# A change to a kernel

A Trainium2 kernel in raw Bass for eight cores. Each change is traced through the code before it is run; then its result is given, and at the end why.

## The inputs

From the reference program:

~~~python
kernel_name = 'mk_sandwich_d1_jaxref_2048_a8a6bc'
def setup_inputs(seed: int = 0):
    np.random.seed(seed)
    _w = jnp.asarray
    def _L0_attn_setup():
        import jax, jax.numpy as jnp
        import numpy as np
        HEADS = 16
        key = jax.random.key(seed)
        ks = jax.random.split(key, 5)
        B, T, D = (2, 2048, 2048)
        s = 0.02
        return {'x': jax.random.normal(ks[0], (B, T, D), dtype=jnp.float32), 'Wq': jax.random.normal(ks[1], (D, D), dtype=jnp.float32) * s, 'Wk': jax.random.normal(ks[2], (D, D), dtype=jnp.float32) * s, 'Wv': jax.random.normal(ks[3], (D, D), dtype=jnp.float32) * s, 'Wo': jax.random.normal(ks[4], (D, D), dtype=jnp.float32) * s}
    _L0_attn_in = _L0_attn_setup()
    def _L0_ffn_setup():
        import jax, jax.numpy as jnp
        import numpy as np
        HIDDEN = 2048
        INTER = 5632
        B, S = (2, 2048)
        def _ternary(key, shape):
            return jax.random.randint(key, shape, -1, 2).astype(jnp.float32)
        key = jax.random.key(seed)
        ks = jax.random.split(key, 7)
        x = jax.random.normal(ks[0], (B, S, HIDDEN), dtype=jnp.float32)
        gate_w = _ternary(ks[1], (INTER, HIDDEN))
        up_w = _ternary(ks[2], (INTER, HIDDEN))
        down_w = _ternary(ks[3], (HIDDEN, INTER))
        gate_s = jax.random.uniform(ks[4], (INTER,), minval=0.01, maxval=0.1, dtype=jnp.float32)
        up_s = jax.random.uniform(ks[5], (INTER,), minval=0.01, maxval=0.1, dtype=jnp.float32)
        down_s = jax.random.uniform(ks[6], (HIDDEN,), minval=0.01, maxval=0.1, dtype=jnp.float32)
        return {'x': x, 'gate_w': gate_w, 'up_w': up_w, 'down_w': down_w, 'gate_s': gate_s, 'up_s': up_s, 'down_s': down_s}
    _L0_ffn_in = _L0_ffn_setup()
    _d = {
        "L0_attn_x": _L0_attn_in["x"],
        "L0_attn_Wq": _L0_attn_in["Wq"],
        "L0_attn_Wk": _L0_attn_in["Wk"],
        "L0_attn_Wv": _L0_attn_in["Wv"],
        "L0_attn_Wo": _L0_attn_in["Wo"],
        "L0_ffn_gate_w": _L0_ffn_in["gate_w"],
        "L0_ffn_up_w": _L0_ffn_in["up_w"],
        "L0_ffn_down_w": _L0_ffn_in["down_w"],
        "L0_ffn_gate_s": _L0_ffn_in["gate_s"],
        "L0_ffn_up_s": _L0_ffn_in["up_s"],
        "L0_ffn_down_s": _L0_ffn_in["down_s"],
    }
    _x0 = _d["L0_attn_x"]
    _d["L0_attn_x"] = jax.random.normal(jax.random.fold_in(jax.random.key(seed), 1), (4, 4096, 2048), dtype=_x0.dtype)
    del _x0
    return _d
~~~

## The kernel

This version passes the check below. Parts that the changes do not touch are left out, as marked.

~~~python
import numpy as np
import concourse.bass as bass
import concourse.mybir as mybir
from concourse.bass_utils import run_bass_kernel_spmd
from contextlib import ExitStack
F32 = mybir.dt.float32
BF16 = mybir.dt.bfloat16
AF = mybir.ActivationFunctionType
ALU = mybir.AluOpType
D = 2048
T = 4096
H = 16
ND = 16
NI = 44
NIG = 11
# ... lines 16 to 19 left out
NA = 18
class Side:
    def __init__(self, k):
        self.k = k
        if k == 0:
# ... lines 25 to 42 stand in the diff
        self.t_own = 128 * self.n_own
        self.chunks = []
        for own, tiles in ((True, self.own), (False, [t for t in self.keys if t not in self.own])):
            for n in range(0, len(tiles), 4):
                self.chunks.append((own, n, tiles[n], len(tiles[n:n + 4])))
        self.col = {t0: (t0 - self.own[0]) for t0, n in self.blocks}
SIDES = (Side(0), Side(1))
NOUT = 128 * max(sd.n_own for sd in SIDES)
ENGS = ("sync", "tensor", "vector", "scalar", "gpsimd")
DMAQ = ("qc",) + tuple(f"qx{i}" for i in range(3)) + ("qw0", "qw1") \
    + ("qcd", "qs0", "qs1", "qs2", "qs3", "qk0", "qk1", "qv0", "qv1", "qwq0", "qwq1", "qcast") \
    + tuple(f"qwo{i}" for i in range(4)) + tuple(f"qr{i}" for i in range(3)) \
    + tuple(f"qy{i}" for i in range(3)) + ("qzs0", "qzs1", "qz0", "qz1") \
    + tuple(f"qg{i}" for i in range(3)) + tuple(f"qd{i}" for i in range(5)) \
    + ("qyl0", "qyl1", "qds", "qdr0", "qdr1") + tuple(f"qo{i}" for i in range(4)) + tuple(f"qf{i}" for i in range(4))
SEMS = ("pe", "dve", "act", "pool") + DMAQ
class Rec:
# ... lines 60 to 65 stand in the diff
            return
        sem, val = ev
        if val <= 0 or self.seen[eng].get(sem, 0) >= val:
            return
        self.seen[eng][sem] = val
        self.items[eng].append(("w", sem, val))
    def op(self, eng, fn, waits=(), inc=None):
        for ev in waits:
            self.wait(eng, ev)
        amt = 0
        if inc is not None:
            amt = 16 if inc in DMAQ else 1
            self.cnt[inc] += amt
        self.items[eng].append(("o", fn, inc, amt))
# ... lines 80 to 85 stand in the diff
    nc = bass.Bass("TRN2", target_bir_lowering=False)
    dts = {}
    for name, shape, dt, kind in [
        ("x", [T, D], F32, "ExternalInput"),
        ("wq", [H, 128, 16 * 128], F32, "ExternalInput"),
        ("wk", [4, 128, 16 * 512], F32, "ExternalInput"),
        ("wv", [4, 128, 16 * 512], F32, "ExternalInput"),
        ("wo", [D, D], F32, "ExternalInput"),
        ("gw", [NIG, 128, 16 * 512], F32, "ExternalInput"),
        ("uw", [NIG, 128, 16 * 512], F32, "ExternalInput"),
        ("dw", [4, 128, NI * 512], F32, "ExternalInput"),
        ("gs2", [128, NI], F32, "ExternalInput"),
        ("us2", [128, NI], F32, "ExternalInput"),
        ("dsb", [128, D], F32, "ExternalInput"),
        ("ident", [128, 128], F32, "ExternalInput"),
        ("ind", [64, NA], F32, "ExternalInput"),
        ("cnt", [128, 40], F32, "ExternalInput"),
        ("side", [1, 1], mybir.dt.int32, "ExternalInput"),
        ("out", [NOUT, D], F32, "ExternalOutput"),
        ("kscr", [H, 128, T], BF16, "Internal"),
        ("vscr", [H, 128, T], BF16, "Internal"),
        ("woc", [D, D], BF16, "Internal"),
        ("gwc", [NIG, 128, 16 * 512], BF16, "Internal"),
        ("uwc", [NIG, 128, 16 * 512], BF16, "Internal"),
        ("dwc", [4, 128, NI * 512], BF16, "Internal"),
        ("yscr", [NOUT // 128, 128, D], F32, "Internal"),
# ... lines 112 to 114 left out
    base = ((nc.sbuf_base + 63) // 64) * 64
    sh = Ctx
    off = base + 204800
    def small(name, shape, dt):
        nonlocal off
        n = shape[1] * (4 if dt == F32 else 2)
# ... lines 121 to 126 stand in the diff
    sh.c64 = small("c64", [64, 128], BF16)
    sh.ind = small("ind_sb", [64, NA], BF16)
    sh.cnt = small("cnt_sb", [128, 40], F32)
    sh.eps = small("eps", [128, 1], F32)
    sh.gs2 = small("gs2_sb", [128, NI], F32)
    sh.us2 = small("us2_sb", [128, NI], F32)
    sh.bna = [small(f"bna{i}", [128, 24], F32) for i in range(2)]
    sh.mva = [small(f"mva{i}", [128, 2], F32) for i in range(2)]
    sh.lva = [small(f"lva{i}", [128, 1], F32) for i in range(2)]
    sh.rsa = [small(f"rsa{i}", [128, 1], F32) for i in range(2)]
    sh.nma = [small(f"nma{i}", [128, 1], F32) for i in range(2)]
    sh.bnb = [small(f"bnb{i}", [128, 24], F32) for i in range(2)]
    sh.mvb = [small(f"mvb{i}", [128, 2], F32) for i in range(2)]
    sh.lvb = [small(f"lvb{i}", [128, 1], F32) for i in range(2)]
    sh.rsb = [small(f"rsb{i}", [128, 1], F32) for i in range(2)]
    sh.bn4 = small("bn4", [128, 96], F32)
    sh.mv4 = small("mv4", [128, 8], F32)
    sh.lv4 = small("lv4", [128, 4], F32)
    sh.rs4 = small("rs4", [128, 4], F32)
    sh.nms = small("nms", [128, 1], F32)
    sh.vs = small("vs", [64, D], BF16)
    assert off <= nc.sbuf_top, f"SBUF overflow: {off} > {nc.sbuf_top}"
    sh.ps = [nc.alloc_psum_tensor(f"ps{i}", [128, 1024], F32) for i in range(4)]
    progs = []
    for sd in SIDES:
        c = Ctx()
        c.nc, c.d, c.sd, c.r = nc, dts, sd, Rec()
        layout(c, base)
        phase_a(c)
# ... lines 156 to 158 left out
        progs.append(c)
    sems = {}
    with ExitStack() as stack:
        for name in SEMS:
# ... lines 163 to 170 stand in the diff
                            inst = it[1](E)
# ... lines 172 to 182 stand in the diff
            blk.vector(mk("vector"))
            blk.scalar(mk("scalar"))
            blk.gpsimd(mk("gpsimd"))
    return nc
def layout(c, base):
    nc, sd = c.nc, c.sd
    kk = sd.k
    def A(name, shape, dt, offset):
# ... lines 191 to 207 stand in the diff
        o_rz = o_pt + 2048 * sd.npt
        o_zad = o_xs + 16 * K
        o_wq = o_xn
        o_q = o_st
        c.xoth = A("xoth", [128, ND * 128 * NA], BF16, offset=2 * ND * sd.t_own)
    assert o_q + 4 * sd.t_own <= 200 * K
    c.xown = A("xown", [128, ND * sd.t_own], BF16, offset=0)
    c.wres = [A(f"wres{i}", [128, 16 * 512], BF16, offset=o_w + i * 16384) for i in range(2)]
    c.xst = [A(f"xst{i}", [128, D], F32, offset=o_xs + i * 8192) for i in range(3)]
    c.xn = [A(f"xn{i}", [128, D], BF16, offset=o_xn + i * 4096) for i in range(2)]
    o_sg = [o_st, o_st + 4096, o_xs + 16384, o_xs + 20480]
    c.stg = [A(f"stg{i}", [128, 4 * 512], BF16, offset=o_sg[i]) for i in range(4)]
    c.idf = A("idf", [128, 128], F32, offset=o_st)
    c.indf = A("indf", [64, NA], F32, offset=o_st + 512)
    if sd.tail:
        c.xsum = A("xsum", [128, D], F32, offset=o_pt)
        c.xhi = A("xhi", [128, D], BF16, offset=o_pt + 8192)
        c.xlo = A("xlo", [128, D], BF16, offset=o_pt + 12288)
        c.sbig = A("sbig", [128, 32 * 64], BF16, offset=o_pt + 16384)
    c.aall = A("aall", [128, H * sd.t_own], BF16, offset=o_aall)
    c.kh = [A(f"kh{i}", [128, TK], BF16, offset=o_kv[i]) for i in range(2)]
    c.vh = [A(f"vh{i}", [128, TK], BF16, offset=o_kv[i] + 2 * TK) for i in range(2)]
    c.pt = [A(f"pt{i}", [128, 1024], BF16, offset=o_pt + i * 2048) for i in range(sd.npt)]
    c.rz = A("rz", [128, 512], F32, offset=o_rz)
    c.zad = A("zad", [128, 1024], F32, offset=o_zad)
    c.zhi = A("zhi", [128, 512], BF16, offset=o_zad + 4096)
# ... lines 234 to 247 stand in the diff
    c.fall = A("fall", [128, 4 * D], F32, offset=o_oth)
    o_dp = [o_xn, o_xn + 4096, o_st, o_st + 4096, 61440]
    c.dp = [A(f"dp{i}", [128, 4 * 512], BF16, offset=o_dp[i]) for i in range(5)]
    c.dr = [A("dr0", [128, 8 * 2048], BF16, offset=o_w),
            A("dr1", [128, 3 * 2048], BF16, offset=o_oth + 32768)]
    o_yr = [45056, 45056 + 8192, o_oth + 32768 + 12288, o_oth + 32768 + 20480]
    c.yr = [A(f"yr{i}", [128, D], F32, offset=o_yr[i]) for i in range(4)]
    c.yl = [A(f"yl{i}", [128, 1024], F32, offset=o_xs + i * 4096) for i in range(2)]
    c.dsb = A("dsb_sb", [128, D], F32, offset=o_xs + 8192)
    c.sg = [A(f"sg{i}", [128, 512], F32, offset=o_xs + 16384 + i * 2048) for i in range(4)]
def bank(c, i):
    return c.ps[i // 2][:, (i % 2) * 512:(i % 2) * 512 + 512]
def dma(c, eng, sem, out_ap, in_ap, waits=()):
    return c.r.op(eng, lambda E: E.dma_start(out_ap, in_ap), waits=waits, inc=sem)
def mm(c, out, lhsT, rhs, start, stop, waits=(), inc=False):
    return c.r.op("tensor", lambda E: E.matmul(out, lhsT, rhs, start=start, stop=stop),
                  waits=waits, inc="pe" if inc else None)
def tp(c, out, in_, waits=(), inc=False):
    return c.r.op("tensor", lambda E: E.transpose(out, in_, c.idn[:]),
                  waits=waits, inc="pe" if inc else None)
def vop(c, name, *args, waits=(), **kw):
    return c.r.op("vector", lambda E: VEC[name](E, *args, **kw), waits=waits, inc="dve")
def sop(c, name, *args, waits=(), **kw):
    return c.r.op("scalar", lambda E: ACT[name](E, *args, **kw), waits=waits, inc="act")
def pop(c, name, *args, waits=(), **kw):
    return c.r.op("gpsimd", lambda E: VEC[name](E, *args, **kw), waits=waits, inc="pool")
VEC = {
# ... lines 275 to 281 left out
    "causal": lambda E, o, pat, fill: E.affine_select(o, o, pattern=pat, compare_op=ALU.is_ge,
                                                      fill=fill[0], base=0, channel_multiplier=-1),
# ... lines 284 to 292 left out
def cast_list(c):
    d = c.d
    todo = []
    for i in range(4):
        s = slice(i * 512, (i + 1) * 512)
        todo.append((d["woc"].ap()[s, :], d["wo"].ap()[s, :]))
    for g in range(NIG):
        for n in ("gw", "uw"):
            o = d[n + "c"].ap()[g].rearrange("p (a b) -> p a b", a=4)
            i = d[n].ap()[g].rearrange("p (a b) -> p a b", a=4)
            todo.append((o, i))
    for s in range(4):
        for hf in range(2):
            q = slice(hf * 11264, (hf + 1) * 11264)
            o = d["dwc"].ap()[s][:, q].rearrange("p (a b) -> p a b", a=11)
            i = d["dw"].ap()[s][:, q].rearrange("p (a b) -> p a b", a=11)
            todo.append((o, i))
    return todo
def next_cast(c, waits):
    if c.casts:
        o, i = c.casts.pop(0)
        c.ev_cast = dma(c, "gpsimd", "qcast", o, i, waits=waits)
def phase_a(c):
# ... lines 316 to 322 stand in the diff
    pop(c, "memset", c.c64[:], 64.0)
    pop(c, "memset", c.ebig[:], 0.0)
    e0 = r.mark("pool")
    pop(c, "memset", c.ebig[:, 31:32], 1.0, waits=[e0])
    ev_const = pop(c, "memset", c.ebig[:, 63:64], 1.0, waits=[e0])
    ev_w = {}
    ev_x = {}
# ... lines 330 to 336 stand in the diff
    ev_xl = {}
    load_x(0)
    load_x(1)
    load_x(2)
    dma(c, "scalar", "qc", c.idf[:], d["ident"].ap())
    ev_cf = dma(c, "scalar", "qc", c.indf[:], d["ind"].ap())
# ... lines 343 to 349 stand in the diff
        ev_zero = pop(c, "memset", c.sbig[:], 0.0)
    def stats(t):
        if t >= NT:
            return
        if t >= 3:
            load_x(t)
        if t == 3:
            ev_w["k0"] = dma(c, "gpsimd", "qw1", c.wres[1][:], d["wk"].ap()[0], waits=[ev_x[3]])
        b = t % 2
        for k in range(4):
            vop(c, "bn", c.bna[b][:, k * 6:(k + 1) * 6], c.xst[t % 3][:, k * 512:(k + 1) * 512],
                waits=[ev_x[t]])
# ... lines 362 to 365 left out
    def apply(t):
# ... lines 367 to 369 left out
        if t >= n_key:
# ... lines 371 to 373 left out
            ev_apply[t] = vop(c, "stt", c.xsum[:], c.xst[t % 3][:], c.rsa[b][:, 0:1], c.xsum[:],
# ... lines 375 to 403 left out
    def proj_tile(kind, g, cc, i, slot, who):
        own, t0, gt, nt = sd.chunks[cc]
# ... lines 406 to 410 left out
        W = nt * 128
# ... lines 412 to 426 left out
        if kind == "k":
            ev = evac(c, who, c.stg[slot][:, i * W:(i + 1) * W], bank(c, pb)[:, 0:W], w)
        else:
            sv = c.stg[slot][:, 0:4 * W].rearrange("p (h t) -> p h t", h=4)[:, :, i * 128:(i + 1) * 128]
            ev = evac(c, who, sv, bank(c, pb).rearrange("p (h t) -> p h t", h=4), w)
# ... lines 432 to 454 left out
    def proj_unit(kind, g, cc):
        slot = ct["unit"] % (2 if g == 0 else 4)
        ct["unit"] += 1
        own, t0, gt, nt = sd.chunks[cc]
        W = nt * 128
# ... lines 460 to 474 left out
    def tail_sum():
# ... lines 476 to 486 left out
        e = vop(c, "copy", B[:, NA, 0:16], o[:, 0:16], waits=[e, ev_zero])
        e = vop(c, "tt", B[:, NA, 16:32], o[:, 0:16], B[:, NA, 0:16], ALU.subtract, waits=[e])
        c.ev_lump = vop(c, "copy", B[:, NA + 32, :], B[:, NA, :], waits=[e])
# ... lines 490 to 516 left out
    ev_idn = vop(c, "copy", c.idn[:], c.idf[:], waits=[ev_cf])
    ev_ind = vop(c, "copy", c.ind[:], c.indf[:], waits=[ev_cf])
# ... lines 519 to 527 left out
    for g in range(1, 4):
        ev_w[f"v{g}"] = dma(c, "gpsimd", "qw0", c.wres[0][:], d["wv"].ap()[g], waits=[r.mark("pe")])
        for cc in range(nch - 2 if g == 1 else 0, nch):
            if g > 1 and cc % 2 == 1:
                next_cast(c, [r.mark("pe")])
# ... lines 533 to 538 stand in the diff
                next_cast(c, [r.mark("pe")])
            proj_unit("v", g, cc)
        vsum_out(g)
        c.ev_v3 = r.mark("pe")
# ... lines 543 to 547 left out
    c.ev_stores = list(ev_store)
    c.ev_pb = ev_pb
def block_units(t0, nt, npe):
    W = 128 * nt
    per = 1024 // W
    full = [[(u + n, 0, n * W, W) for n in range(per)] for u in range(0, t0 - t0 % per, per)]
    if nt == 4:
# ... lines 555 to 561 left out
    nd = len(full) - npe
# ... lines 563 to 567 left out
def phase_b(c):
    d, r, sd = c.d, c.r, c.sd
    TO = sd.t_own
    TK = 128 * len(sd.keys)
    NPT = sd.npt
    width = [128 * nt for t0, nt in sd.blocks]
    ev_kl, ev_vl, ev_wq = {}, {}, {}
    ev_head_end = {}
    def load_kv(h):
# ... lines 577 to 579 left out
        if h == 0:
            w += c.ev_ln1
        elif h == 1:
            w += [c.ev_v3]
        else:
            w += [ev_head_end[h - 2]]
        ev_kl[h] = dma(c, "sync", f"qk{s}", c.kh[s][:], d["kscr"].ap()[h][:, 0:TK], waits=w)
# ... lines 587 to 593 stand in the diff
    st = {"qbank": c.ev_vs}
    def q_ops(h):
        s = h % 2
        ops = []
        for q0 in range(0, TO, 512):
            for j in range(ND):
                def one(q0=q0, q1=min(q0 + 512, TO), j=j):
                    w = []
                    if j == 0:
                        w = [ev_wq[h], st["qbank"], c.ev_xown]
                    e = mm(c, bank(c, 7)[:, 0:q1 - q0], c.wqh[s][:, j * 128:(j + 1) * 128],
                           c.xown[:, j * TO + q0:j * TO + q1],
                           start=(j == 0), stop=(j == ND - 1), waits=w, inc=(j == ND - 1))
                    if j == ND - 1:
                        ev_qlast[h] = e
                        we = [e] + ([ev_head_end[h - 2]] if h >= 2 else c.ev_stores)
                        st["qbank"] = sop(c, "copy", c.qh[s][:, q0:q1],
                                          bank(c, 7)[:, 0:q1 - q0], waits=we)
                        ev_q[h] = st["qbank"]
                ops.append(one)
        return ops
# ... lines 615 to 622 stand in the diff
    steps = []
    for bi, (h, n) in enumerate(blocks):
        t0, nt = sd.blocks[n]
        us = block_units(t0, nt, sd.npe[t0])
        for k, u in enumerate(us):
            steps.append((bi, h, n, k, u, k == len(us) - 1))
    N = len(steps)
    per_head = N // H
    ev_qk, ev_exp, ev_sel, ev_pvm, ev_zac, ev_zmm = {}, {}, {}, {}, {}, {}
    ev_last_pv, ev_mul, ev_zlo, ev_zbc, ev_rz = {}, {}, {}, {}, {}
    ev_lnread = {}
    end_step = {}
    for s, (bi, h, n, k, u, last) in enumerate(steps):
        if last:
# ... lines 637 to 645 stand in the diff
        return c.ps[s % 2]
    def by_pe(s):
        return steps[s][4][3]
    def qk(s):
        bi, h, n, k, u, last = steps[s]
        K, Q = c.kh[h % 2], c.qh[h % 2]
        o = S(s)
        q0 = 128 * (sd.blocks[n][0] - sd.own[0])
        w = [ev_kl[h], ev_q[h]]
        w += [ev_exp[s - 2]] if s >= 2 else c.ev_pb
        for m, (kt, c0, pc, pw) in enumerate(u[0]):
            ev_qk[s] = mm(c, o[:, pc:pc + pw], K[:, kt * 128:(kt + 1) * 128],
                          Q[:, q0 + c0:q0 + c0 + pw], start=True, stop=True,
                          waits=w if m == 0 else (), inc=(m == len(u[0]) - 1))
    def exp(s):
        bi, h, n, k, u, last = steps[s]
        P, o = c.pt[s % NPT], S(s)
        w = [ev_qk[s]]
        if s >= NPT:
            w += [ev_pvm[s - NPT], ev_zac.get(s - NPT), ev_zmm.get(s - NPT)]
# ... lines 666 to 669 left out
        if u[2]:
            a, st_ = u[2]
            v = P[:, a:a + 2 * st_].rearrange("p (a b) -> p a b", a=2)[:, :, 0:128]
            ev_sel[s] = pop(c, "causal", v, [[0, 2], [1, 128]], c.one, waits=[ev_exp[s]])
    def skipped(n):
        t0, nt = sd.blocks[n]
        return c.ind[:, sd.col[t0]:sd.col[t0] + nt].unsqueeze(2).to_broadcast([64, nt, 128])
    def pv(s):
        bi, h, n, k, u, last = steps[s]
        V, P = c.vh[h % 2], c.pt[s % NPT]
        W = width[n]
# ... lines 681 to 695 left out
    def zmm(s):
        bi, h, n, k, u, last = steps[s]
        P = c.pt[s % NPT]
        W = width[n]
# ... lines 700 to 712 left out
    def zbc(bi):
        W = width[blocks[bi][1]]
        zb = bank(c, 6)[:, 0:W]
        mm(c, zb, c.onesb[:], c.zhi[:, 0:W], start=False, stop=False, waits=[ev_zlo[bi]])
        ev_zbc[bi] = mm(c, zb, c.onesb[:], c.zlo[:, 0:W], start=False, stop=True, inc=True)
    def zacc(s):
        bi, h, n, k, u, last = steps[s]
        P, Z = c.pt[s % NPT], c.zad
        W = width[n]
# ... lines 722 to 737 left out
    def combine(bi):
        Z = c.zad
        W = width[blocks[bi][1]]
        half = 512
        while half >= W:
# ... lines 743 to 748 left out
    def lnexp(bi):
        W = width[blocks[bi][1]]
# ... lines 751 to 753 left out
    def mul(bi):
        h, n = blocks[bi]
        W = width[n]
        a0 = h * TO + 128 * (sd.blocks[n][0] - sd.own[0])
        ev_mul[bi] = vop(c, "tt", c.aall[:, a0:a0 + W], bank(c, 4 + bi % 2)[:, 0:W], c.rz[:, 0:W],
                         ALU.mult, waits=[ev_rz[bi], ev_last_pv[bi], c.ev_a_pe])
    fill = []
    zlag = 4
    for s in range(N + 8):
        if s < N:
            bi, h, n, k, u, last = steps[s]
# ... lines 765 to 770 stand in the diff
                    next_cast(c, [r.mark("pe")])
                    if sd.k == 0:
                        next_cast(c, [r.mark("pe")])
            qk(s)
        if 2 <= s < N + 2:
# ... lines 776 to 791 stand in the diff
            exp(s)
        for b in at_ln.get(s, ()):
            lnexp(b)
        if 1 <= s < N + 1 and not by_pe(s - 1):
            zacc(s - 1)
            if by_pe(s):
                combine(steps[s][0])
    while c.casts:
        next_cast(c, [])
    c.ev_q_done = ev_qlast[H - 1]
    c.ev_head14 = ev_head_end[H - 2]
    c.ev_b_pe = r.mark("pe")
    c.ev_b_dve = r.mark("dve")
    c.ev_b_act = r.mark("act")
    c.ev_b_pool = r.mark("pool")
    c.ev_mulof = {}
    for i, (t0, nt) in enumerate(sd.blocks):
        for t in range(nt):
            c.ev_mulof[t0 + t - sd.own[0]] = ev_mul[nb - len(sd.blocks) + i]
    c.ev_exp_last = ev_exp[N - 1]
def phase_w(c):
    d, r, sd = c.d, c.r, c.sd
    TO = sd.t_own
    tiles = [t0 + t - sd.own[0] for t0, nt in sd.blocks for t in range(nt)]
    NW = len(tiles)
    c.tiles = tiles
    place = [(b, k) for b, m in enumerate(sd.ffn) for k in range(m)]
    c.first = [place.index((b, 0)) for b in range(len(sd.ffn))]
    ev_wo = []
    for ds in range(4):
        ev_wo.append(dma(c, "sync", f"qwo{ds}",
                         c.wo[:].rearrange("p (h o) -> p h o", h=H)[:, :, ds * 512:(ds + 1) * 512],
                         d["woc"].ap().rearrange("(h p) o -> p h o", p=128)[:, :, ds * 512:(ds + 1) * 512],
                         waits=[c.ev_q_done, c.ev_cast]))
    ev_xl, ev_yst, ev_rs, ev_y, ev_z, ev_tp, ev_ev, ev_zst = {}, {}, {}, {}, {}, {}, {}, {}
    ev_stt = {}
    def load_x(n):
        if n >= NW:
            return
        t = tiles[n]
        if sd.k == 0 and n < 3:
            w = [c.ev_b_dve, c.ev_b_pe, c.ev_b_act]
        elif n < 2:
            w = [c.ev_head14]
        elif n == 2:
            w = [c.ev_b_dve, c.ev_b_pe]
# ... lines 838 to 844 stand in the diff
    def wo_mm(n):
        t = tiles[n]
        for ds in range(4):
            b = ring(n, ds)
            for h in range(H):
                w = []
                if h == 0:
                    w = [ev_wo[ds], c.ev_mulof[t], ev_bank.get(b), c.ev_exp_last]
                    if b >= 4:
                        w += [c.ev_b_dve]
                e = mm(c, bank(c, b), c.aall[:, h * TO + t * 128:h * TO + (t + 1) * 128],
                       c.wo[:, h * D + ds * 512:h * D + (ds + 1) * 512],
                       start=(h == 0), stop=(h == H - 1), waits=w, inc=(h == H - 1))
            ev_mm[(n, ds)] = e
    ev_mm = {}
    def post(n):
        s2, s3 = n % 2, n % 3
        t = tiles[n]
        X = c.xy[s3]
        for ds in range(4):
            vop(c, "bn", c.bna[s2][:, ds * 6:(ds + 1) * 6], bank(c, ring(n, ds)), waits=[ev_mm[(n, ds)]])
# ... lines 866 to 871 left out
        for ds in range(4):
# ... lines 873 to 877 left out
        ev_yst[n] = dma(c, "scalar", f"qy{s3}", d["yscr"].ap()[t], X[:], waits=[ev_stt[n]])
        for ds in range(4):
# ... lines 880 to 887 left out
    def turn(n):
        s2 = n % 2
        t = tiles[n]
        for hf in range(2):
            ob = bank(c, 6 + hf).bitcast(BF16)
            for jj in range(8):
                j = hf * 8 + jj
                w = []
                if jj == 0:
                    w = [ev_z[n], ev_ev.get((n - 1, hf)), c.ev_b_act]
                e = tp(c, ob[:, jj * 128:(jj + 1) * 128], c.zn[s2][:, j * 128:(j + 1) * 128],
                       waits=w, inc=(jj == 7))
            ev_tp[n] = e
            w = [e, ev_zst.get(n - 2)]
            ev_ev[(n, hf)] = sop(c, "copy", c.zst[s2][:, hf * 1024:(hf + 1) * 1024], ob, waits=w)
        blk, k = place[n]
        ev_zst[n] = dma(c, "scalar", f"qzs{s2}",
                        d["zscr"].ap()[blk][:, 0:2048 * sd.ffn[blk]].rearrange(
                            "p (j t) -> p j t", j=16)[:, :, k * 128:(k + 1) * 128],
                        c.zst[s2][:].rearrange("p (j t) -> p j t", j=16),
# ... lines 908 to 912 left out
    c.ev_slab = {}
    for n in range(NW):
        wo_mm(n)
        if n >= 1:
# ... lines 917 to 928 stand in the diff
    c.ev_zst, c.ev_yst, c.ev_ev, c.ev_bankw, c.ev_tpw, c.ev_zw = ev_zst, ev_yst, ev_ev, ev_bank, ev_tp, ev_z
def phase_c(c):
    d, r, sd = c.d, c.r, c.sd
    NB = len(sd.ffn)
    L = c.NW - 1
    slabs = [(b, ig, n) for b in range(NB) for ig in range(NIG) for n in ("gw", "uw")]
    ev_slab_done, ev_dp, ev_dp_done = {}, {}, {}
# ... lines 936 to 942 stand in the diff
        b, ig, n = slabs[k]
        s = k % 3
        w = [ev_slab_done[k - 3]] if k >= 3 else [c.ev_w_pe]
        ev_slab[k] = dma(c, "sync", f"qg{s}", c.slab[s][:], d[n + "c"].ap()[ig], waits=w)
    def load_dp(k):
        if k >= NB * 44 or k in ev_dp:
            return
        s = k % 5
        if k >= 5:
            w = [ev_dp_done[k - 5]]
        else:
            w = [c.ev_w_pe, c.ev_zst[L - 1], c.ev_zst[L], c.ev_tpw[L]]
        kk = k % 44
        ds, q = kk // 11, kk % 11
        ev_dp[k] = dma(c, "sync", f"qd{s}", c.dp[s][:],
                       d["dwc"].ap()[ds][:, q * 2048:(q + 1) * 2048], waits=w)
    def load_zt(b):
        if b >= NB:
            return
        last = c.first[b] + sd.ffn[b] - 1
# ... lines 963 to 972 stand in the diff
    ev_bank[7] = None
    ev_sg = [None] * 4
    ev_h = {}
    ev_hall_free = c.ev_w_pe
    ev_dsb = None
    ev_fst = [None] * 4
# ... lines 979 to 987 left out
    def last_quarter(b, ev_dr, ev_yr):
        W = 128 * sd.ffn[b]
        nt = sd.ffn[b]
        for t in range(nt):
            F = c.fall[:, t * D:(t + 1) * D]
            Y = c.yr[t]
            row = c.tiles[c.first[b] + t]
            for i in range(NI):
                part, off = (0, i * 512) if i < 32 else (1, (i - 32) * 512)
                w = [ev_bank[4 + t]] if i == 0 else []
                if t == 0:
                    w.append(ev_dr[part])
                e = mm(c, bank(c, 4 + t), c.hall[:, i * W + t * 128:i * W + (t + 1) * 128],
                       c.dr[part][:, off:off + 512], start=(i == 0), stop=(i == NI - 1),
                       waits=w, inc=(i == NI - 1))
            ev = vop(c, "tt", F[:, 1536:2048], bank(c, 4 + t), c.dsb[:, 1536:2048], ALU.mult,
                     waits=[e, ev_dsb, ev_fst[t]])
            ev = vop(c, "bn", c.bn4[:, t * 24 + 18:t * 24 + 24], F[:, 1536:2048], waits=[ev])
            mv, lv, rs = c.mv4[:, 2 * t:2 * t + 2], c.lv4[:, t:t + 1], c.rs4[:, t:t + 1]
            ev = vop(c, "agg", mv, c.bn4[:, t * 24:(t + 1) * 24], waits=[ev])
            e1 = sop(c, "act", lv, mv[:, 1:2], AF.Ln, bias=c.eps[:, 0:1], waits=[ev])
            e1 = sop(c, "act", rs, lv, AF.Exp, scale=-0.5, waits=[e1])
            e2 = vop(c, "stt", c.nma[t % 2][:], mv[:, 0:1], -1.0, rs, ALU.mult, ALU.mult, waits=[e1])
            for hf in range(2):
                sl = slice(hf * 1024, (hf + 1) * 1024)
                e3 = sop(c, "act", Y[:, sl], Y[:, sl], AF.Identity, bias=c.nma[t % 2][:, 0:1],
                         waits=[e2, ev_yr[t]])
                e4 = vop(c, "stt", F[:, sl], F[:, sl], rs, Y[:, sl], ALU.mult, ALU.add, waits=[e3])
                ev = dma(c, "sync", f"qf{t}", d["out"].ap()[row * 128:(row + 1) * 128, sl], F[:, sl],
                         waits=[e4])
            ev_out.append(ev)
    for b in range(NB):
# ... lines 1020 to 1025 stand in the diff
                for j in range(ND):
                    w = []
                    if j == 0:
                        w = [c.ev_zt[b], ev_slab[k], ev_bank[jj]]
                    e = mm(c, bank(c, jj)[:, 0:W], c.slab[k % 3][:, j * 512 + jj * 128:j * 512 + (jj + 1) * 128],
                           c.zt[b % 2][:, j * W:(j + 1) * W],
                           start=(j == 0), stop=(j == ND - 1), waits=w, inc=(j == ND - 1))
                it = ig * 4 + jj
                w = [e, ev_sg[jj]]
                if b == 0 and ig == 0:
                    w += slot_free(2)
                ev_silu[jj] = sop(c, "act", c.sg[jj][:, 0:W], bank(c, jj)[:, 0:W], AF.Silu,
                                  scale=c.gs2[:, it:it + 1], waits=w)
                ev_bank[jj] = ev_silu[jj]
            ev_slab_done[k] = e
            if b == 0 and ig == 0:
                c.turn_last()
                ev_bank[6] = c.ev_ev[(L, 0)]
                ev_bank[7] = c.ev_ev[(L, 1)]
                ev_dsb = dma(c, "sync", "qds", c.dsb[:], d["dsb"].ap(),
                             waits=slot_free(1))
            load_slab(k + 3)
            for jj in range(4):
                for j in range(ND):
                    w = []
                    if j == 0:
                        w = [ev_slab[k + 1], ev_bank[4 + jj]]
                    e = mm(c, bank(c, 4 + jj)[:, 0:W],
                           c.slab[(k + 1) % 3][:, j * 512 + jj * 128:j * 512 + (jj + 1) * 128],
                           c.zt[b % 2][:, j * W:(j + 1) * W],
                           start=(j == 0), stop=(j == ND - 1), waits=w, inc=(j == ND - 1))
                it = ig * 4 + jj
                ev_h[it] = vop(c, "stt", c.hall[:, it * W:(it + 1) * W], bank(c, 4 + jj)[:, 0:W],
                               c.us2[:, it:it + 1], c.sg[jj][:, 0:W], ALU.mult, ALU.mult,
                               waits=[e, ev_silu[jj], ev_hall_free])
                ev_sg[jj] = ev_h[it]
                ev_bank[4 + jj] = ev_h[it]
            ev_slab_done[k + 1] = e
            if ig < NIG - 1:
# ... lines 1065 to 1083 stand in the diff
                kd = b * 44 + ds * 11 + q
                for ii in range(4):
                    i = q * 4 + ii
                    for t in range(nt):
                        w = []
                        if i == 0:
                            w.append(ev_bank[b0 + t])
                        if t == 0:
                            w += [ev_dp[kd], ev_h[i]]
                        fin = ii == 3 and t == nt - 1
                        e = mm(c, bank(c, b0 + t), c.hall[:, i * W + t * 128:i * W + (t + 1) * 128],
                               c.dp[kd % 5][:, ii * 512:(ii + 1) * 512],
                               start=(i == 0), stop=(i == NI - 1), waits=w,
                               inc=(fin or i == NI - 1))
                        if i == NI - 1:
# ... lines 1099 to 1109 stand in the diff
                    load_zt(b + 2)
            for t in range(nt):
# ... lines 1112 to 1117 stand in the diff
        em = r.mark("dve")
        for t in range(nt):
            vop(c, "agg", c.mv4[:, 2 * t:2 * t + 2], c.bn4[:, t * 24:(t + 1) * 24], waits=[em])
        em = r.mark("dve")
        var = c.mv4[:, 0:2 * nt].rearrange("p (t k) -> p t k", k=2)[:, :, 1:2].rearrange("p t k -> p (t k)")
        e1 = sop(c, "act", c.lv4[:, 0:nt], var, AF.Ln, bias=c.eps[:, 0:1], waits=[em])
        e1 = sop(c, "act", c.rs4[:, 0:nt], c.lv4[:, 0:nt], AF.Exp, scale=-0.5, waits=[e1])
        for t in range(nt):
            F = c.fall[:, t * D:(t + 1) * D]
            row = c.tiles[f0 + t]
            ea = vop(c, "ts", F, F, c.mv4[:, 2 * t:2 * t + 1], c.rs4[:, t:t + 1],
                     ALU.subtract, ALU.mult, waits=[e1, em])
            for hf in range(2):
                n = (f0 + t) * 2 + hf
                w = [ev_ya[n - 2]] if n >= 2 else slot_free(0)
                w.append(c.ev_yst[f0 + t])
                el = dma(c, "gpsimd", f"qyl{hf}", c.yl[hf][:],
                         d["yscr"].ap()[row][:, hf * 1024:(hf + 1) * 1024], waits=w)
                FF = c.fall[:, t * D + hf * 1024:t * D + (hf + 1) * 1024]
                ev_ya[n] = pop(c, "tt", FF, FF, c.yl[hf][:], ALU.add, waits=[el, ea])
            ev_fst[t] = dma(c, "gpsimd", f"qo{t}", d["out"].ap()[row * 128:(row + 1) * 128, :], F,
# ... lines 1139 to 1142 left out
def kernel(L0_attn_x, L0_attn_Wq, L0_attn_Wk, L0_attn_Wv, L0_attn_Wo,
# ... lines 1144 to 1151 left out
    wq = cols(L0_attn_Wq, 128)
    wk = cols(L0_attn_Wk, 512)
    wv = cols(L0_attn_Wv, 512)
    wo = np.ascontiguousarray(np.asarray(L0_attn_Wo, dtype=f))
    gw = cols(np.asarray(L0_ffn_gate_w, dtype=f).T, 512)
    uw = cols(np.asarray(L0_ffn_up_w, dtype=f).T, 512)
    dwT = np.asarray(L0_ffn_down_w, dtype=f).T
    dw = np.ascontiguousarray(dwT.reshape(NI, 128, 4, 512).transpose(2, 1, 0, 3)).reshape(4, 128, NI * 512)
    gs2 = np.ascontiguousarray(np.asarray(L0_ffn_gate_s, dtype=f).reshape(NI, 128).T)
    us2 = np.ascontiguousarray(np.asarray(L0_ffn_up_s, dtype=f).reshape(NI, 128).T)
    dsb = np.ascontiguousarray(np.broadcast_to(np.asarray(L0_ffn_down_s, dtype=f), (128, D)))
    ident = np.eye(128, dtype=f)
    tabs = []
    for sd in SIDES:
        after = np.zeros((32, NA), dtype=f)
        for q, t in enumerate(sd.own):
            after[t + 1:, q] = 1.0
        cnt = np.zeros((5, 8), dtype=f)
        for n, (t0, nt) in enumerate(sd.blocks):
            col = after.sum(0)[t0 - sd.own[0]:t0 - sd.own[0] + nt]
            cnt[n] = np.tile(col * nt / 8.0, 8 // nt)
        tabs.append((np.concatenate([after, after]),
                     np.ascontiguousarray(np.broadcast_to(cnt.reshape(1, 40), (128, 40)))))
    if "nc" not in _NC_CACHE:
        _NC_CACHE["nc"] = build_nc()
    nc = _NC_CACHE["nc"]
# ... lines 1178 to 1184 stand in the diff
    out = np.empty((4, T, D), dtype=f)
    for core in range(8):
        b, sd = core // 2, SIDES[core % 2]
        out[b, 128 * sd.own[0]:128 * sd.own[0] + sd.t_own, :] = res.results[core]["out"][:sd.t_own]
    return out
~~~

## The check

Each version is built for the chip and then run in the instruction-level simulator with its race detector on. The run must end, and the outputs must be finite and agree with the reference within bounds. A version can fail by a data race, a semaphore race, a deadlock, NaN or inf, wrong values, a read of memory that it has not written, or a refusal by the build. The simulator fills memory that was never written with NaN and refuses most reads of bytes that still belong to an earlier tile.

## Change 1, to the kernel above

~~~diff
--- before.py
+++ after.py
@@ -25,18 +25,18 @@
             self.own = list(range(NA))
             self.order = list(range(NT))
             self.blocks = [(4, 4), (8, 4), (12, 4), (16, 2), (0, 4)]
-            self.npe = {4: 1, 8: 1, 12: 2, 16: 1, 0: 0}
+            self.npe = {4: 1, 8: 2, 12: 2, 16: 2, 0: 0}
+            self.lag = {4: 2, 8: 2, 12: 1, 16: 0, 0: 2}
             self.ffn = [4, 4, 4, 3, 3]
             self.npt = 6
-            self.fill = 4
         else:
             self.own = list(range(NA, NT))
             self.order = self.own + list(range(NA))
             self.blocks = [(18, 4), (22, 4), (26, 4), (30, 2)]
             self.npe = {18: 2, 22: 3, 26: 3, 30: 2}
+            self.lag = {18: 3, 22: 3, 26: 3, 30: 3}
             self.ffn = [4, 4, 3, 3]
             self.npt = 7
-            self.fill = 2
         self.keys = list(range(self.own[-1] + 1))
         self.tail = [t for t in self.order if t not in self.keys]
         self.n_own = len(self.own)
@@ -60,6 +60,7 @@
     def __init__(self):
         self.items = {e: [] for e in ENGS}
         self.cnt = {s: 0 for s in SEMS}
+        self.common = {e: 0 for e in ENGS}
         self.seen = {e: {} for e in ENGS}
     def wait(self, eng, ev):
         if ev is None:
@@ -80,6 +81,8 @@
         return (inc, self.cnt[inc]) if inc else None
     def mark(self, sem):
         return (sem, self.cnt[sem])
+    def fork(self):
+        self.common = {e: len(self.items[e]) for e in ENGS}
 class Ctx:
     pass
 def build_nc():
@@ -121,6 +124,7 @@
         t = nc.alloc_sbuf_tensor_at(name, shape, dt, offset=off)
         off += (n + 31) // 32 * 32
         return t
+    sh.one = []
     sh.idn = small("idn", [128, 128], BF16)
     sh.onesb = small("onesb", [128, 128], BF16)
     sh.ebig = small("ebig", [128, 96], BF16)
@@ -163,8 +167,8 @@
             sems[name] = stack.enter_context(nc.semaphore(name))
         with nc.Block() as blk:
             def mk(ename):
-                def emit(E, c):
-                    for it in c.r.items[ename]:
+                def emit(E, items):
+                    for it in items:
                         if it[0] == "w":
                             E.wait_ge(sems[it[1]], it[2])
                         else:
@@ -172,11 +176,14 @@
                             if it[2] is not None:
                                 inst.then_inc(sems[it[2]], it[3])
                 def f(E):
+                    n = progs[0].r.common[ename]
+                    assert n == progs[1].r.common[ename]
+                    emit(E, progs[0].r.items[ename][:n])
                     side = E.value_load(dts["side"].ap())
                     with E.If(side < 1):
-                        emit(E, progs[0])
+                        emit(E, progs[0].r.items[ename][n:])
                     with E.Else():
-                        emit(E, progs[1])
+                        emit(E, progs[1].r.items[ename][n:])
                 return f
             blk.sync(mk("sync"))
             blk.tensor(mk("tensor"))
@@ -191,17 +198,17 @@
         return nc.alloc_sbuf_tensor_at(f"{name}_{kk}", shape, dt, offset=base + offset)
     K = 1024
     TK = 128 * len(sd.keys)
+    o_w, o_xs, o_xn, o_st = 128 * K, 160 * K, 184 * K, 192 * K
     if kk == 0:
-        o_w, o_xs, o_xn, o_st = 72 * K, 104 * K, 128 * K, 136 * K
-        o_aall = 72 * K
-        o_kv = [144 * K, 144 * K + 2 * 2 * TK]
-        o_pt = 144 * K + 8 * TK
+        o_aall = 128 * K
+        o_kv = [72 * K, 72 * K + 2 * 2 * TK]
+        o_pt = 72 * K + 8 * TK
         o_rz = o_pt + 2048 * sd.npt
         o_zad = o_rz + 2048
         o_wq = o_zad + 6144
         o_q = o_wq + 8192
+        assert o_q + 4 * sd.t_own <= o_aall
     else:
-        o_w, o_xs, o_xn, o_st = 128 * K, 160 * K, 184 * K, 192 * K
         o_aall = 64 * K
         o_kv = [o_xs, o_w]
         o_pt = o_w + 16 * K
@@ -234,14 +241,16 @@
     c.zlo = A("zlo", [128, 512], BF16, offset=o_zad + 5120)
     c.wqh = [A(f"wqh{i}", [128, 16 * 128], BF16, offset=o_wq + i * 4096) for i in range(2)]
     c.qh = [A(f"qh{i}", [128, sd.t_own], BF16, offset=o_q + i * 2 * sd.t_own) for i in range(2)]
-    o_w, o_xs, o_xn, o_st = 128 * K, 160 * K, 184 * K, 192 * K
+    o_xy = 72 * K if kk == 0 else o_xs
     c.wo = A("wo_sb", [128, H * D], BF16, offset=0)
-    c.xy = [A(f"xy{i}", [128, D], F32, offset=o_xs + i * 8192) for i in range(3)]
-    c.zn = [A(f"zn{i}", [128, D], BF16, offset=o_xn + i * 4096) for i in range(2)]
-    c.zst = [A(f"zst{i}", [128, 16 * 128], BF16, offset=o_st + i * 4096) for i in range(2)]
+    c.xy = [A(f"xy{i}", [128, D], F32, offset=o_xy + i * 8192) for i in range(3)]
+    c.zn = [A(f"zn{i}", [128, D], BF16, offset=o_xy + 24 * K + i * 4096) for i in range(2)]
+    c.zst = [A(f"zst{i}", [128, 16 * 128], BF16, offset=o_xy + 32 * K + i * 4096) for i in range(2)]
     o_oth = 64 * K
     c.hall = A("hall", [128, NI * 512], BF16, offset=0)
     o_sl = [o_w + 16384, 45056, o_oth + 49152]
+    if kk == 0:
+        o_sl.reverse()
     c.slab = [A(f"slab{i}", [128, 16 * 512], BF16, offset=o_sl[i]) for i in range(3)]
     o_zt = [o_w, o_oth + 32768]
     c.zt = [A(f"zt{i}", [128, 16 * 512], BF16, offset=o_zt[i]) for i in range(2)]
@@ -316,7 +325,6 @@
     d, r, sd = c.d, c.r, c.sd
     c.casts = cast_list(c)
     n_key = len(sd.keys)
-    c.one = []
     c.r.op("gpsimd", lambda E: c.one.append(E.to_reg(1.0)))
     pop(c, "memset", c.eps[:], EPS)
     pop(c, "memset", c.onesb[:], 1.0)
@@ -330,7 +338,7 @@
     def load_x(t):
         w = [ev_apply[t - 3]] if t >= 3 else []
         ev_x[t] = dma(c, "sync", f"qx{t % 3}", c.xst[t % 3][:],
-                      d["x"].ap()[sd.order[t] * 128:(sd.order[t] + 1) * 128, :], waits=w)
+                      d["x"].ap()[t * 128:(t + 1) * 128, :], waits=w)
     ev_apply = {}
     ev_rs = {}
     ev_tp = {}
@@ -343,7 +351,8 @@
     for name, t in (("cnt", c.cnt), ("gs2", c.gs2), ("us2", c.us2)):
         c.ev_c = dma(c, "scalar", "qcd", t[:], d[name].ap())
     sop(c, "act", c.lva[1][:], c.eps[:], AF.Ln, waits=[ev_const])
-    ev_w["v0"] = dma(c, "gpsimd", "qw0", c.wres[0][:], d["wv"].ap()[0], waits=[ev_x[1]])
+    ev_w["v0"] = dma(c, "gpsimd", "qw0", c.wres[0][:], d["wv"].ap()[0])
+    r.fork()
     if sd.tail:
         pop(c, "memset", c.xsum[:], 0.0)
         pop(c, "memset", c.nms[:], 0.0)
@@ -533,6 +542,8 @@
             proj_unit("k", g - 1, cc)
         if g == 1:
             c.ev_ln1 = [ev_apply[NT - 1], ev_xl[(n_key - 1, 1)]]
+            c.ev_wq0 = [dma(c, "gpsimd", f"qwq{h}", c.wqh[h][:], d["wq"].ap()[h], waits=c.ev_ln1)
+                        for h in range(2)]
         ev_w[f"k{g}"] = dma(c, "gpsimd", "qw1", c.wres[1][:], d["wk"].ap()[g], waits=[r.mark("pe")])
         for cc in range(nch):
             if cc % 2 == 1:
@@ -587,7 +598,7 @@
         ev_vl[h] = dma(c, "sync", f"qv{s}", c.vh[s][:], d["vscr"].ap()[h][:, 0:TK])
     def load_wq(h):
         s = h % 2
-        w = list(c.ev_ln1) if h < 2 else [ev_qlast[h - 2]]
+        w = [ev_qlast[h - 2]]
         ev_wq[h] = dma(c, "gpsimd", f"qwq{s}", c.wqh[s][:], d["wq"].ap()[h], waits=w)
     ev_qlast = {}
     ev_q = {}
@@ -615,8 +626,7 @@
     c.ev_xown = c.ev_ln1[1]
     load_kv(0)
     load_kv(1)
-    load_wq(0)
-    load_wq(1)
+    ev_wq.update(enumerate(c.ev_wq0))
     for f in q_ops(0):
         f()
     blocks = [(h, n) for h in range(H) for n in range(len(sd.blocks))]
@@ -637,9 +647,11 @@
             end_step[bi] = s
     nb = len(blocks)
     all_pe = [t0 == 0 for t0, nt in sd.blocks]
-    at_ln, at_mul = {}, {}
+    at_sum, at_ln, at_mul = {}, {}, {}
     for b in range(nb):
-        late = 2 if all_pe[blocks[b][1]] else 0
+        late = sd.lag[sd.blocks[blocks[b][1]][0]]
+        if not all_pe[blocks[b][1]]:
+            at_sum.setdefault(end_step[b] + 2 + late, []).append(b)
         at_ln.setdefault(end_step[b] + 3 + late, []).append(b)
         at_mul.setdefault(end_step[b] + 4 + late, []).append(b)
     def S(s):
@@ -765,6 +777,7 @@
             if s % per_head == 0:
                 if h + 1 < H:
                     fill.extend(q_ops(h + 1))
+                    n_fill = len(fill)
                 if h + 2 < H:
                     load_wq(h + 2)
                 if h >= 1:
@@ -776,16 +789,16 @@
             pv(s - 2)
             if by_pe(s - 2) and not all_pe[steps[s - 2][2]]:
                 zmm(s - 2)
-                if steps[s - 2][5]:
-                    zbc(steps[s - 2][0])
         if zlag <= s < N + zlag and all_pe[steps[s - zlag][2]]:
             zmm(s - zlag)
+        for b in at_sum.get(s, ()):
+            zbc(b)
         if s < N and s % per_head == 2 and 1 <= h < H - 1:
             load_kv(h + 1)
-        if s < N:
-            for _ in range(sd.fill):
-                if fill:
-                    fill.pop(0)()
+        if s < N and fill:
+            left = n_fill - n_fill * (s % per_head + 1) // (per_head - 2)
+            while fill and len(fill) > left:
+                fill.pop(0)()
         for b in at_mul.get(s, ()):
             mul(b)
         if s < N:
@@ -838,7 +851,7 @@
         else:
             w = [ev_yst[n - 3], ev_z[n - 3]]
         ev_xl[n] = dma(c, "sync", f"qr{n % 3}", c.xy[n % 3][:],
-                       d["x"].ap()[(sd.own[0] + t) * 128:(sd.own[0] + t + 1) * 128, :], waits=w)
+                       d["x"].ap()[t * 128:(t + 1) * 128, :], waits=w)
     def ring(n, ds):
         return (4 * n + ds + 2) % 6
     ev_bank = {}
@@ -917,12 +930,13 @@
             turn(n - 1)
         post(n)
         load_x(n + 3)
+        if n == 4:
+            c.ev_slab[0] = dma(c, "sync", "qg0", c.slab[0][:], d["gwc"].ap()[0],
+                               waits=[c.ev_b_pe, c.ev_b_dve, c.ev_b_act, c.ev_b_pool, c.ev_cast])
         if n == 4 and sd.k == 1:
             c.ev_zt[0] = dma(c, "sync", "qz0", c.zt[0][:, 0:2048 * sd.ffn[0]],
                              d["zscr"].ap()[0][:, 0:2048 * sd.ffn[0]],
                              waits=[ev_zst[2], ev_zst[3], c.ev_b_pe])
-            c.ev_slab[0] = dma(c, "sync", "qg0", c.slab[0][:], d["gwc"].ap()[0],
-                               waits=[c.ev_b_pe, c.ev_b_dve, c.ev_b_act, c.ev_b_pool, c.ev_cast])
     c.NW = NW
     c.ev_w_pe = ev_mm[(NW - 1, 3)]
     c.turn_last = lambda: turn(NW - 1)
@@ -936,7 +950,7 @@
     ev_slab = c.ev_slab
     def slot_free(i):
         n = max(n for n in range(c.NW) if n % 3 == i)
-        return [c.ev_yst[n], c.ev_zw[n]]
+        return [c.ev_yst[n], c.ev_zw[n], c.ev_w_pe]
     def load_slab(k):
         if k >= len(slabs) or k in ev_slab:
             return
@@ -963,10 +977,11 @@
         w = [c.ev_zst[last - 1], c.ev_zst[last], c.ev_w_pe]
         if b >= 2:
             w.append(ev_up_done[b - 2])
-        if last == L:
-            w.append(c.ev_zst[L])
+        if b == 1:
+            w += [c.ev_zst[L - 1], c.ev_zst[L], c.ev_tpw[L]]
         n = 2048 * sd.ffn[b]
         c.ev_zt[b] = dma(c, "sync", f"qz{b % 2}", c.zt[b % 2][:, 0:n], d["zscr"].ap()[b][:, 0:n], waits=w)
+    all_slots = slot_free(0) + slot_free(1) + slot_free(2)
     ev_up_done = {}
     ev_bank = {b: c.ev_bankw.get(b) for b in range(6)}
     ev_bank[6] = None
@@ -1020,6 +1035,16 @@
         nt = sd.ffn[b]
         W = 128 * nt
         f0 = c.first[b]
+        lastb = b == NB - 1
+        ev_dr, ev_yr = [None] * 2, [None] * nt
+        early = range(0, 4) if b % 2 == 1 else range(8, 11)
+        def load_dr(q, ev):
+            part, o = (0, q) if q < 8 else (1, q - 8)
+            ev_dr[part] = dma(c, "sync", f"qdr{part}", c.dr[part][:, o * 2048:(o + 1) * 2048],
+                              d["dwc"].ap()[3][:, q * 2048:(q + 1) * 2048], waits=[ev])
+        def load_yr(t):
+            ev_yr[t] = dma(c, "sync", f"qf{t}", c.yr[t][:], d["yscr"].ap()[c.tiles[f0 + t]],
+                           waits=[ev_up_done[b], c.ev_yst[f0 + t]])
         for ig in range(NIG):
             k = 2 * (b * NIG + ig)
             for jj in range(4):
@@ -1065,19 +1090,24 @@
                 load_slab(k + 4)
             if b == 0 and ig == 0:
                 load_zt(1)
+            if lastb and ig == 2:
+                for q in early:
+                    load_dr(q, ev_up_done[b - 1])
+            if ig == NIG - 3:
+                for q in range(5):
+                    load_dp(b * 44 + q)
             if ig == NIG - 1:
                 ev_up_done[b] = e
-                for q in range(5):
-                    load_dp(b * 44 + q)
         ev_stat = {}
-        lastb = b == NB - 1
+        rest = []
         if lastb:
-            ev_dr = []
-            for n, (q0, q1) in enumerate(((0, 8), (8, 11))):
-                ev_dr.append(dma(c, "sync", f"qdr{n}", c.dr[n][:],
-                                 d["dwc"].ap()[3][:, q0 * 2048:q1 * 2048], waits=[ev_up_done[b]]))
-            ev_yr = [dma(c, "sync", f"qf{t}", c.yr[t][:], d["yscr"].ap()[c.tiles[f0 + t]],
-                         waits=[ev_up_done[b], c.ev_yst[f0 + t]]) for t in range(nt)]
+            for q in range(11):
+                if q not in early:
+                    rest.append(lambda q=q: load_dr(q, ev_up_done[b]))
+                if q % 3 == 2 and q // 3 < nt:
+                    rest.append(lambda t=q // 3: load_yr(t))
+            if nt == 4:
+                rest.append(lambda: load_yr(3))
         for ds in range(3 if lastb else 4):
             b0 = 4 * (ds % 2)
             for q in range(11):
@@ -1099,11 +1129,13 @@
                             sl = slice(t * D + ds * 512, t * D + (ds + 1) * 512)
                             ev_bank[b0 + t] = vop(c, "tt", c.fall[:, sl], bank(c, b0 + t),
                                                   c.dsb[:, ds * 512:(ds + 1) * 512], ALU.mult,
-                                                  waits=[e, ev_dsb, ev_fst[t]])
+                                                  waits=[e, ev_dsb, ev_fst[t]] + (all_slots if b == 0 else []))
                             ev_stat[(t, ds)] = ev_bank[b0 + t]
                 ev_dp_done[kd] = e
                 if ds * 11 + q + 5 < (33 if lastb else 44):
                     load_dp(kd + 5)
+                if rest and (ds * 11 + q) % 2 == 1:
+                    rest.pop(0)()
                 if ds == 0 and q == 8:
                     for n in range(3):
                         load_slab(2 * NIG * (b + 1) + n)
@@ -1112,6 +1144,8 @@
                 vop(c, "bn", c.bn4[:, t * 24 + ds * 6:t * 24 + ds * 6 + 6],
                     c.fall[:, t * D + ds * 512:t * D + (ds + 1) * 512], waits=[ev_stat[(t, ds)]])
         if lastb:
+            while rest:
+                rest.pop(0)()
             last_quarter(b, ev_dr, ev_yr)
             break
         ev_hall_free = e
@@ -1178,7 +1212,8 @@
     in_maps = []
     for core in range(8):
         b, k = core // 2, core % 2
-        in_maps.append(dict(x=np.ascontiguousarray(x[b]), wq=wq, wk=wk, wv=wv, wo=wo, gw=gw, uw=uw, dw=dw,
+        rows = np.concatenate([np.arange(128 * t, 128 * t + 128) for t in SIDES[k].order])
+        in_maps.append(dict(x=np.ascontiguousarray(x[b][rows]), wq=wq, wk=wk, wv=wv, wo=wo, gw=gw, uw=uw, dw=dw,
                             gs2=gs2, us2=us2, dsb=dsb, ident=ident, ind=tabs[k][0], cnt=tabs[k][1],
                             side=np.array([[k]], dtype=np.int32)))
     res = run_bass_kernel_spmd(nc, in_maps, core_ids=list(range(8)))
~~~

### Trace

1. Hunks in order.
- Side: `npe` of side 0 blocks 8 and 16 rises from 1 to 2; a `lag` table appears; `fill` goes.
- Rec: `common`, `fork()`; `sh.one` is one shared list.
- Emission: the prefix comes from `progs[0]` ahead of `value_load` and the branch.
- Layout: side 0 phase A moves to 128K to 200K, `o_aall` to 128K, kv, pt, wqh and qh to 72K and up; phase W `xy`, `zn`, `zst` go to 72K; side 0 slab offsets are reversed.
- Phase A: x rows by `t`; `v0` loses its wait; `r.fork()`; the first two wq loads move into g == 1.
- Phase B: `at_sum` schedules `zbc`; q fill is paced by `n_fill`.
- Phase W: x rows by `t`; slab 0 is preloaded on both sides.
- Phase C: `slot_free` gains `c.ev_w_pe`; `load_zt(1)` waits change; `all_slots`; `load_dr`, `load_yr`, `rest`; dp loads start at ig 8.
- Host: x rows are permuted.

2. Common prefix. The operations before `r.fork()` are the `E.to_reg` call, memsets, x loads 0 to 2, the constant loads, an Ln and the v0 load. Do side 1's addresses agree with `progs[0]`? `o_w, o_xs, o_xn, o_st = 128K, 160K, 184K, 192K` is now unconditional, so `wres`, `xst` and `idf` coincide, and the small tensors are shared. Both recorders counted the same increments, so later wait values hold in either branch. The assert compares only lengths. The printed operations show no side test.

3. `c.one`. Only side 0's `E.to_reg` lambda is emitted. Would side 1's `fill[0]` find an empty list? `sh` is the class `Ctx`, phase_a no longer rebinds `c.one`, and the prefix is emitted first, so both branches see the one register.

4. x rows. Side 1's `order` is tiles 18 to 31, then 0 to 17. Host rows follow it, so phase A row block t is tile order[t]. Phase W's `t` is already tile minus own[0], which is the local block. Side 0 is the identity. Output rows are untouched.

5. v0 without `ev_x[1]`: `wres[0]` is fresh at 128K and the source is an input. Its F32 to BF16 cast stays on gpsimd, the queue that the Trainium skill's DMA page requires for casts. Nothing was protected by that wait.

6. Side 0 space in bytes: `xown` is 32*2304 = 73728. kv 73728 to 92160, pt to 104448, rz to 106496, zad to 112640, wqh to 120832, qh to 130048. The assert against 131072 holds. `aall` takes 73728 bytes from 131072 and ends at 204800, the limit of the area. Tail buffers start at `o_pt` (92160) and sbig ends at 112640, just where wqh begins. `aall` keeps its old offset relative to `wres`, `xst`, `xn` and `stg`, so the same waits cover the shift.

7. Early wq. On side 1 `wqh` lies on `xn`. The loads carry `waits=c.ev_ln1`: the last apply plus the last transposed-tile evacuation, which follows the PE reads of xn. On side 0 the bytes have no earlier user. `ev_wq.update(enumerate(c.ev_wq0))` supplies keys 0 and 1 before `q_ops(0)`. The producers of ev_ln1 come earlier in the record, so the gpsimd wait forms no cycle with the k1 load behind it.

8. Can a delayed `zbc` meet the next block's sums in bank 6? `combine` runs on a DVE to PE transition, so DVE units come first. Lines 555 to 567 and 700 to 712 are omitted. The old block 0 had its last zmm at end+4 and its lnexp at end+5, with block 4 next and one full DVE unit; that works only if block 4's first PE unit follows at least three DVE units, so the two diagonal units must be on DVE. Then the DVE counts D are 3, 4, 6 and at least 2 for blocks 4, 8, 12 and 16. Next zmm is at end+3+D, next combine at end+1+D, lnexp at end+3+lag, zbc at end+2+lag. The need is lag < D(next): 4 to 8 gives 2 < 4; 8 to 12, 2 < 6; 12 to 16, 1 < 2; 0 to 4, 2 < 3. Block 16 to 0: lnexp at end+3, zmm from end+5. Side 1 has 3 against at least 5.

9. PV banks alternate. Block b's mul is at end+4+lag, and block b+2's pv begins at end+3+L(b+1). Tightest: block 16, L=2: 4 < 5. Block 0, L=4: 6 < 7. Block 12: 5 < 8. So `ev_mul` exists before each reuse. `rz` is likewise read by mul before the next lnexp in program order. The last mul falls at N+6 on side 1, inside `range(N + 8)`.

10. Fill. Side 0: 5*16 = 80 ops over 25 steps; after step 0, 3 are done; after step 4, 17; at step 22, 80*23//23 empties the list. The first evacuation comes at step 4, after the previous head's final pv at step 1. Head 15 adds nothing. The next qk therefore finds `ev_q`.

11. Phase W side 0: xy 72K to 96K, zn to 104K, zst to 112K. The first x loads wait for PE, DVE and ACT of phase B; pool's masks precede the pv reads they feed. Slab 0 at 112K to 128K starts exactly at zst's end and covers old wqh and qh bytes; its waits name all four engines and `c.ev_cast`, the last count on `qcast`, so every cast has landed.

12. Phase C side 0 overlaps. `fall` (64K to 96K) covers xy: its first writes in b == 0 wait `all_slots`, holding the yst store and z event of the last three tiles. `zt1` (96K to 112K) covers zn and zst: `load_zt(1)` follows `turn_last()` and waits `ev_zst[L-1]`, `ev_zst[L]`, `ev_tpw[L]`. yl, dsb, sg and slab 2 now lie on aall; `c.ev_w_pe` closes each. dp at ig 8 waits for w_pe too, and later blocks wait `ev_dp_done[k-5]`, already recorded.

13. Last block. Side 0, b=4 even: early q 8..10 fill dr1 over zt1, last read by b=3 and closed by `ev_up_done[b - 1]`. Side 1, b=3 odd: early q 0..3 fill 128K to 144K, which is zt0 of b=2. The other parts and yr overlap slabs or the live zt and wait `ev_up_done[b]`. `ev_dr[part]` ends as the total, 128 or 48, so sharing a semaphore cannot release it early; the skill asks for the full increment. `rest` has 11 entries on side 0 and 10 on side 1; 16 odd slots drain it, with nt = 3 giving yr 0, 1, 2.

14. Weighing: no printed line leaves an unordered access or a missing event. The riskiest new access is side 0's `fall` write over `xy`, closed by `+ (all_slots if b == 0 else [])`; next is the lagged bank 6 sum, whose margin depends partly on unprinted zmm waits. The forecast is a pass.

Verdict before the run: it passes the check (chance of passing: 85 in 100).

### Result

The version read memory that it had not written, or went out of bounds.

~~~text
RuntimeError: Attempt to read data for sbuf tensor xst0_1_150 (id: 113) accessed memory that's potentially conflicting with
  - xst0_0_79 (line 198, 
~~~

## Trying a fix

The message, cut after `(line 198, `, says that a read through `xst0_1` met bytes held by `xst0_0`. `layout` runs once per side and `A` allocates `{name}_{kk}`, so each side has its own handle on the same 160K bytes. The added `emit(E, progs[0].r.items[ename][:n])` makes every core load x through side 0's `xst`; the side 1 arm's `bn` then reads through `xst0_1`, which nothing has written. Equal addresses, as in step 2, are not enough. The same slip waits for `xst` 1 and 2, `wres[0]` loaded by `v0`, `idf` and `indf`. The repair must give both programs one handle for each buffer that crosses `r.fork()`; doing it after `layout` keeps the shared prefix and leaves every offset alone.

~~~diff
--- before.py
+++ after.py
@@ -157,4 +157,7 @@
         c.nc, c.d, c.sd, c.r = nc, dts, sd, Rec()
         layout(c, base)
+        if progs:
+            p = progs[0]
+            c.wres, c.xst, c.idf, c.indf = p.wres, p.xst, p.idf, p.indf
         phase_a(c)
         phase_b(c)
~~~

Side 1's recorded reads now name the tensors that the prefix wrote, and its later x and weight loads write those same handles. Offsets, shapes, waits and counts do not change, and no SBUF space is added; side 1's own four sets of handles merely stay unused. The moved side 0 layout or the lagged sums could hide a second fault. The printed waits appear to cover both, so a pass is likelier. Chance of passing: 85 in 100.

The patched version passed the check.

The run confirms that the shared handles satisfy the check; no chip run was made. The patch only quiets it: addresses, waits and instructions stay the same, and no overlap is given up. The try's "makes every core load x through side 0's `xst`" holds for x loads 0 to 2 only; `load_x(3)` and later ones are issued inside each arm. `wres[1]` is shared too, though no printed prefix line writes it.

## Why change 1 failed

The rule comes from the message and the check's description: the checker ties SBUF bytes to the tensor that wrote them and refuses most reads through another tensor at the same address. Before change 1 no recorded operation was emitted ahead of the branch, only the load of `side`, so each arm wrote and read its own side's tensors. By the code, a chip would read the bytes that the DMA wrote, after the same `qx0` wait; only the checker objects.

The trace in hindsight. Step 2 failed. It asked "Do side 1's addresses agree with `progs[0]`?" and took equal offsets as enough: "`wres`, `xst` and `idf` coincide". Whether the simulator treats tensors at equal addresses as interchangeable was never asked, although the printed `f"{name}_{kk}"` shows one tensor per side.

Step 3 traced the sharing of `c.one`, where the change had provided a shared object, but its question was not carried over to the buffers that the prefix writes. Step 5 called `wres[0]` fresh and looked only at its write, not at side 1's later read through its own tensor. Step 14's "no printed line leaves an unordered access or a missing event" weighed events alone and left tensor identity out.

The recounted numbers in steps 6, 10 and 13 hold.

To carry over. When instructions recorded by one program are emitted for a second one too, check that every buffer they write, and that the second program reads before writing it anew, is the same tensor object in both. Equal offsets with the same shape and dtype satisfy the chip but not this checker.
